# A change to a kernel

A Trainium2 kernel in raw Bass. Each change is traced through the code before it is run; then its result is given, and at the end why.

## The inputs

From the reference program:

~~~python
kernel_name = 'mk_gnn_preln_d1_gnn_r8_d11a39'
_drawn_inputs = setup_inputs
def setup_inputs(seed: int=0):
    np.random.seed(seed)
    _w = jnp.asarray
    def _rec_inputs():
        import jax
        import jax.numpy as jnp
        _gk = jax.random.key(seed)
        x = -0.0005121 + 1.001 * jax.random.normal(jax.random.fold_in(_gk, 1), (6250, 64), jnp.float32)
        src = jax.random.randint(jax.random.fold_in(_gk, 2), (200000,), 0, 6250, jnp.int32)
        dst = jax.random.randint(jax.random.fold_in(_gk, 3), (200000,), 0, 6250, jnp.int32)
        _o = jnp.argsort(dst, stable=True)
        src = src[_o]
        dst = dst[_o]
        edge_type_16 = jax.random.randint(jax.random.fold_in(_gk, 12), (200000,), 0, 16, jnp.int32)
        return (x, src, dst, edge_type_16)
    x, src, dst, edge_type_16 = _rec_inputs()
    def _L0_gnn_setup():
        import jax, jax.numpy as jnp
        import numpy as np
        N_NODES = 6250
        N_EDGES = 100000
        D_IN = 64
        D_OUT = 64
        NUM_RELS = 16
        key = jax.random.key(seed)
        k1, k2, k3, k4, k5 = jax.random.split(key, 5)
        feat = jax.random.normal(k1, (N_NODES, D_IN), dtype=jnp.float32)
        weight = jax.random.normal(k2, (NUM_RELS, D_IN, D_OUT), dtype=jnp.float32) * 0.05
        src = jax.random.randint(k3, (N_EDGES,), 0, N_NODES, dtype=jnp.int32)
        dst = jax.random.randint(k4, (N_EDGES,), 0, N_NODES, dtype=jnp.int32)
        etypes = jax.random.randint(k5, (N_EDGES,), 0, NUM_RELS, dtype=jnp.int32)
        return {'feat': feat, 'weight': weight, 'src': src, 'dst': dst, 'etypes': etypes}
    _L0_gnn_all = _L0_gnn_setup()
    _L0_gnn_in = {k: v for k, v in _L0_gnn_all.items() if k in ('weight',)}
    del _L0_gnn_all
    return {'x': x, 'src': src, 'dst': dst, 'edge_type_16': edge_type_16, 'L0_gnn_weight': _L0_gnn_in['weight']}
def setup_inputs(seed=0):
    import zlib
    import numpy as np
    out = dict(_drawn_inputs(seed))
    spreads = {}
    factors = {}
    for name, (base, spread) in spreads.items():
        noise = np.random.default_rng([zlib.crc32(name.encode()), seed]).standard_normal(out[name].shape)
        drawn = base * np.exp(spread * noise) if base else spread * noise
        out[name] = jnp.asarray(drawn.astype(out[name].dtype))
    for name, factor in factors.items():
        out[name] = (out[name] * factor).astype(out[name].dtype)
    return out
~~~

## The kernel

This version passes the check below. Parts that the changes do not touch are left out, as marked.

~~~python
import itertools
from contextlib import ExitStack
import numpy as np
import concourse.bass as bass
import concourse.mybir as mybir
F32 = mybir.dt.float32
F16 = mybir.dt.float16
BF16 = mybir.dt.bfloat16
I32 = mybir.dt.int32
ALU = mybir.AluOpType
ACT = mybir.ActivationFunctionType
AX = mybir.AxisListType.X
P = 128
EPS = 1e-5
BANK = 512
def spread(t, n):
    return t.rearrange("p (m o) -> p m o", o=1).to_broadcast([t.shape[0], t.shape[1], n])
def repeat(t, n):
    return t.rearrange("p (o m) -> p o m", o=1).to_broadcast([t.shape[0], n, t.shape[1]])
def gnn_program(nc, x, src, dst, etype, weight, out):
    N, D = x.shape
    E = src.shape[0]
    R = weight.shape[0]
    NT = -(-N // P)
    NLAST = N - (NT - 1) * P
# ... lines 26 to 36 stand in the diff
    S_END = NS * SEDGE
    PJ, PW, PRING, PHOTS = 6, 32, 8, 6
    PEDGE = PJ * P
    NP = -(-(E - S_END) // PEDGE)
    PREST = E - S_END - (NP - 1) * PEDGE
    PFIRST = (PEDGE - PREST) // P
    PSKIP = PEDGE - PREST - PFIRST * P
    tiles_of = lambda m: range(PFIRST if m == NP - 1 else 0, PJ)
    rows_of = lambda m, j: slice(PSKIP if m == NP - 1 and j == PFIRST else 0, P)
    BCR = 2
    PAIRS = -(-NT // 2)
    TRING = 3
    NFULL = N // NT
    NODD = N - NFULL * NT
# ... lines 51 to 80 stand in the diff
        return (k - 1) // 5 + 1 if k < T_PIECES and (k - 1) % 5 == 0 and (k - 1) // 5 + 1 < PAIRS else None
    def product(k):
        i = (k - 1) // 5
# ... lines 84 to 86 left out
    EREM = E - (ET - 1) * P
    EB = -(-ET // P)
    GST = 8
# ... lines 90 to 94 left out
    PALL = sum(len(tiles_of(m)) for m in range(NP))
    before = lambda m: m * PJ
    marks, starts, now = [], [], 0.0
    for i, (n, c) in enumerate(STREAM):
        if c == 0:
            starts.append(now)
        now += 0.1
# ... lines 102 to 108 stand in the diff
            for b in banks_of(last_n, last_c):
# ... lines 110 to 116 stand in the diff
        if n >= 2 and n % 2 == 0 and c == weigh_at[n]:
# ... lines 118 to 129 stand in the diff
    batches = [[m for m in range(NP) if batch[m] == k] for k in range(NPR // 2 + 1)]
    adds_of = lambda k: GR * (k >= 1) + len(batches[k])
    added_by = lambda k: sum(adds_of(i) for i in range(k + 1))
    def target_bank(k):
        return ps[(7, 5)[k % 2]]
# ... lines 135 to 141 stand in the diff
        return max((v for v in range(max(0, u - 3), u) if gather_bank(v) == gather_bank(u)), default=-1)
    table = nc.dram_tensor("table", [NT * P * R, D], F32).ap()
    rel_dram = nc.dram_tensor("rel_dram", [NPR * SQ, P], F16).ap()
    ctx = ExitStack()
    sb = lambda name, shape, dt=F32: ctx.enter_context(nc.sbuf_tensor(name, shape, dt))
    sem = lambda name: ctx.enter_context(nc.semaphore(name))
    with ctx:
        x_sb = sb("x_sb", [P, NT, D])
        h_sb = sb("h_sb", [P, NT, D])
        res = h_sb
        parts = sb("parts", [P, NT, ROW], BF16)
        w_cat = sb("w_cat", [P, R, D])
        ident = sb("ident", [P, P])
# ... lines 155 to 165 stand in the diff
        iota_key = sb("iota_key", [P, R * SW], F16)
        iota_slot = sb("iota_slot", [P, P], F16)
        iota_range = sb("iota_range", [P, SQ], F16)
        iota_win = sb("iota_win", [P, PW])
        node_id = sb("node_id", [P, SK])
        tri = sb("tri", [P, P], F16)
        ones = sb("ones", [P, P], F16)
# ... lines 173 to 175 left out
        excess = sb("excess", [P, 3])
# ... lines 177 to 188 left out
        at = 0
# ... lines 190 to 199 left out
        g_nat = {name: u1[:, i * EB * P:(i + 1) * EB * P] for i, name in enumerate(("src", "typ", "dst", "row", "dstf"))}
# ... lines 201 to 207 left out
        agg = u2[:, a0:a0 + GR * KEYS].rearrange("p (s c) -> p s c", s=GR)
        a0 += GR * KEYS
        slot_hot = u2[:, a0:a0 + PT * CAP // 2].bitcast(F16).rearrange("p (c z) -> p c z", z=CAP)
# ... lines 211 to 219 left out
        ps = [ctx.enter_context(nc.psum_tensor(f"ps{i}", [P, BANK], F32)) for i in range(8)]
# ... lines 221 to 223 left out
        s_w, s_wc = sem("s_w"), sem("s_wc")
        s_id, s_const, s_acc0 = sem("s_id"), sem("s_const"), sem("s_acc0")
        s_src_s, s_typ_s, s_dst_s, s_src_p, s_typ_p, s_dst_p = (
            sem(f"s_{n}") for n in ("src_s", "typ_s", "dst_s", "src_p", "typ_p", "dst_p"))
        s_ln, s_cent, s_sq0, s_sq, s_var, s_std, s_h = (sem(f"s_{n}") for n in ("ln", "cent", "sq0", "sq", "var", "std", "h"))
        s_ix, s_base_s, s_base_p, s_row_s, s_row_p = (sem(f"s_{n}") for n in ("ix", "base_s", "base_p", "row_s", "row_p"))
        s_nat_q, s_nat_k, s_nat_p, s_turn_s, s_turned_s = (sem(f"s_{n}") for n in ("nat_q", "nat_k", "nat_p", "turn_s", "turned_s"))
        s_excess, s_excessT, s_flag = sem("s_excess"), sem("s_excessT"), sem("s_flag")
        s_rest, s_mid, s_split = sem("s_rest"), sem("s_mid"), sem("s_split")
        s_tpc, s_tev = sem("s_tpc"), sem("s_tev")
        s_tw = [sem(f"s_tw{k}") for k in range(TRING)]
        s_ranges, s_ranked, s_slots, s_vals, s_z, s_zev, s_relT, s_relrow = (
# ... lines 236 to 241 stand in the diff
        s_hotp, s_sump, s_mid_fl = sem("s_hotp"), sem("s_sump"), sem("s_mid_fl")
        s_over = sem("s_over")
        s_done, s_oT, s_half, s_res = sem("s_done"), sem("s_oT"), sem("s_half"), sem("s_res")
        s_out = [sem("s_out_sp"), sem("s_out_act")]
        s_gpad, s_gld, s_gprep, s_gT, s_gE = (sem(f"s_{n}") for n in ("gpad", "gld", "gprep", "gT", "gE"))
        s_gix, s_goh, s_gmm, s_gadd = (sem(f"s_{n}") for n in ("gix", "goh", "gmm", "gadd"))
        s_gg = [sem(f"s_gg{k}") for k in range(GST)]
# ... lines 249 to 339 left out
        def _(pool):
# ... lines 341 to 358 left out
            for c in (1, 2):
                a, b = CH[c]
                pool.wait_ge(s_cent, c + 1)
                pool.tensor_tensor(squares[:, a:b, :], centred[:, a:b, :], centred[:, a:b, :], ALU.mult).then_inc(s_sq, 1)
            for c in (0, 1):
                a, b = CH[c]
                pool.wait_ge(s_rest, c + 1)
                pool.tensor_copy(parts[:, a:b, D:2 * D], centred[:, a:b, :]).then_inc(s_mid, 1)
                pool.wait_ge(s_mid, c + 1)
                pool.tensor_tensor(parts[:, a:b, 2 * D:], centred[:, a:b, :], parts[:, a:b, D:2 * D], ALU.subtract).then_inc(s_split, 1)
            pool.wait_ge(s_split, 2)
            pool.wait_ge(s_rest, 4)
            for k in range(8):
                width = (NT * P + PW) // 8
                pool.memset(accT[:, k * width:(k + 1) * width], 0.0).then_inc(s_acc0, 1)
# ... lines 374 to 391 stand in the diff
                    pool.memset(g_nat[name][:, :], 0.0).then_inc(s_gpad, 1)
                pool.wait_ge(s_gE, len(gbanks))
                def gather(s, tiles):
                    pool.wait_ge(s_gix, s + 1)
                    pool.nop(nofuse=True)
                    for k in range(tiles):
                        rows = EREM if tiles < GST and k == tiles - 1 else P
                        pool.indirect_dma_start(
                            out=g_msg[0:rows, k, :], out_offset=None, in_=table,
                            in_offset=bass.IndirectOffsetOnAxis(ap=g_idx[0:rows, k:k + 1], axis=0),
# ... lines 402 to 407 left out
        def _(act):
# ... lines 409 to 411 left out
            for arr, name, s in ((src, "src_p", s_src_p), (etype, "typ_p", s_typ_p), (dst, "dst_p", s_dst_p)):
                there = arr[S_END:S_END + (NP - 1) * PEDGE].rearrange("(s f) -> s f", s=NP - 1)
                for low, high in ((0, PEVEN), (PEVEN, NP - 1)):
                    act.dma_start(nat[name][low:high, :].bitcast(I32), there[low:high, :]).then_inc(s, 16)
                act.dma_start(nat[name][NP - 1:NP, :].bitcast(I32), arr[E - PEDGE:E].rearrange("(s f) -> s f", s=1)).then_inc(s, 16)
# ... lines 417 to 421 left out
                act.wait_ge(s_var, c + 1)
                act.activation(stat_std[:, a:b], stat_var[:, a:b], ACT.Sqrt).then_inc(s_std, 1)
            def take_turned(n):
# ... lines 425 to 431 stand in the diff
                if k >= T_PIECES:
                    r = k - T_PIECES
                    there, a, b = (row_idx, key_p)[r // 2], r % 2 * (PJ // 2), (PJ // 2, PJ)[r % 2]
                    act.copy(there[:, a:b, :], piece_bank(k)[:, 0:(b - a) * NP].rearrange("p (j s) -> p j s", s=NP)).then_inc(s_tev, 1)
                elif turns(k) is not None:
                    i = turns(k)
                    act.copy(hT[0:D * blocks_of(i), i % 2, :], piece_bank(k)[0:D * blocks_of(i), 0:P]).then_inc(s_tev, 1)
                else:
                    i, j = product(k)
                    n = blocks_of(i)
                    if j == 0 and i >= TRING:
                        act.wait_ge(s_tw[i % TRING], 16 * (i // TRING))
                    half, t = j // n, j % n
# ... lines 445 to 451 stand in the diff
                if g >= 3:
                    act.wait_ge(s_khot, (g - 2) * SQ)
                    act.wait_ge(s_relT, g - 2)
                act.copy(z_sb[:, g % 3, :, :].rearrange("p v q -> p (v q)"), ps[6][:, 0:2 * SQ]).then_inc(s_zev, 1)
            def take_rel(g):
                act.wait_ge(s_relT, g + 1)
# ... lines 458 to 463 stand in the diff
                for j in range(5):
                    take_piece(1 + 5 * i + j)
# ... lines 466 to 478 left out
            def take_messages(n, c):
                for b in banks_of(n, c):
                    u = n * GB + b
                    act.wait_ge(s_gat, u + 1)
                    if u >= MB:
                        last_n, last_b = divmod(u - MB, GB)
                        act.wait_ge(s_agg, last_n * SQ + min(2 * last_b + 2, SQ))
                    width = min(2, SQ - 2 * b)
                    act.copy(msg_s[:, u % MB, 0:width, :].rearrange("p q c -> p (q c)"),
                             ps[gather_bank(u)][:, 0:width * ROW]).then_inc(s_gev, 1)
            def take_sums(n):
                act.wait_ge(s_agg, (n + 1) * SQ)
                g = n // 2
                if g >= 1:
                    act.wait_ge(s_fl, g)
                for a in range(2):
# ... lines 495 to 510 stand in the diff
                    act.wait_ge(s_gT, n + 1)
                    act.copy(g_row[:, a * P:b * P], ps[n % 4][:, 0:(b - a) * P])
                    act.copy(g_key[:, a * P:b * P], ps[4 + n % 4][:, 0:(b - a) * P]).then_inc(s_gE, 1)
# ... lines 514 to 516 left out
        def _(dve):
            steps = [0]
            def step(ins):
                steps[0] += 1
                ins.then_inc(s_ix, 1)
                dve.wait_ge(s_ix, steps[0])
# ... lines 523 to 569 left out
            dve.tensor_scalar(base_s[0:NS, :], min_s[0:NS, :], 0.0, float(N), ALU.max, ALU.min).then_inc(s_base_s, 1)
# ... lines 571 to 573 left out
            dve.scalar_tensor_tensor(dst_s, typ_s.bitcast(I32), float(SW), dst_s, ALU.mult, ALU.add).then_inc(s_nat_k, 1)
            def gathered_indices():
                src_p, typ_p, dst_p = (nat[n][0:NP, :] for n in ("src_p", "typ_p", "dst_p"))
                dve.wait_ge(s_dst_p, 48)
                dve.tensor_reduce(min_p[0:NP, :], dst_p.bitcast(I32), AX, ALU.min)
                step(dve.tensor_reduce(max_p[0:NP, :], dst_p.bitcast(I32), AX, ALU.max))
                dve.tensor_scalar(base_p[0:NP, :], min_p[0:NP, :], 0.0, float(N), ALU.max, ALU.min).then_inc(s_base_p, 1)
# ... lines 581 to 587 stand in the diff
                if g == 0:
                    dve.wait_ge(s_const, 8)
                    dve.wait_ge(s_turned_s, 2)
# ... lines 591 to 615 stand in the diff
            sort_ranges(0)
            variance(1)
            variance(2)
# ... lines 619 to 625 stand in the diff
            split(2)
            a, b = CH[2]
# ... lines 628 to 634 stand in the diff
                dve.wait_ge(s_bc[b], 16 * (n // BCR + 1))
                if part >= HRING:
                    last_n, last_c = divmod(part - HRING, len(HCH))
                    dve.wait_ge(s_gat, GB * last_n + -(-HCH[last_c][1] // 2))
                for k in range(SK):
                    there = min(high, (NT - k + SK - 1) // SK)
                    last = dve.tensor_scalar(hot[:, part % HRING, k, 0:(there - low) * P], bc[:, b, low * P:there * P],
                                             node_id[:, k:k + 1], None, ALU.is_equal)
                last.then_inc(s_hot, 1)
            def key_hots(n, low, high):
                dve.wait_ge(s_zev, n + 1)
                for q in range(low, high):
                    v = n * SQ + q
                    if v >= KR:
                        dve.wait_ge(s_agg, v - KR + 1)
                    dve.tensor_scalar(khot[:, v % KR, :], iota_key[:, :], z_sb[:, n % 3, 1, q:q + 1], None, ALU.is_equal).then_inc(s_khot, 1)
# ... lines 651 to 659 left out
            def add_sums(k):
# ... lines 661 to 670 left out
                _, bases = nc.values_load_multi_w_load_instructions(
# ... lines 672 to 674 left out
                if batches[k]:
                    dve.wait_ge(s_sump, batches[k][-1] + 1)
                for i, base in enumerate(bases):
                    add(slice(0, P), base, SW, slice(i * SW, (i + 1) * SW))
                if batches[k]:
                    if batches[k][0] == 0:
                        dve.wait_ge(s_row_p, 16)
                    _, bases = nc.values_load_multi_w_load_instructions(
                        base_row[0:1, NS + batches[k][0]:NS + batches[k][-1] + 1], engines=[dve.engine], min_val=0, max_val=N,
                        skip_runtime_bounds_check_because="the bases are clamped to it where they are made")
                    for m, base in zip(batches[k], bases):
# ... lines 686 to 723 stand in the diff
                    step(dve.tensor_reduce(flag[:, :], ps[6][0:1, 0:P], AX, ALU.max))
                    dve.tensor_scalar(flag_int[:, :], flag[:, :], 0.0, None, ALU.max).then_inc(s_flag, 1)
            def last_sums(dve):
                before_last = added[0]
                add_sums(NPR // 2 - 1)
                add_sums(NPR // 2)
                all_added, added[0] = added[0], before_last
                return all_added
            def general(dve):
                dve.wait_ge(s_add, last_sums(dve))
# ... lines 734 to 740 stand in the diff
                    dve.tensor_copy(g_idx[:, :], g_row[:, bass.ts(s, GST)]).then_inc(s_gix, 1)
                    for w in range(NT):
                        u = s * NT + w
                        step_key = spread(g_key[:, bass.ts(s, GST)], P)
                        dve.scalar_tensor_tensor(g_hot[:, :, :], step_key, float(-w * P), repeat(iota_slot[:, :], GST),
                                                 ALU.add, ALU.is_equal).then_inc(s_goh, 1)
                        dve.wait_ge(s_gmm, u + 1)
                        here = accT[0:D, w * P:(w + 1) * P]
                        dve.tensor_tensor(here, here, ps[0][0:D, 0:P], ALU.add).then_inc(s_gadd, 1)
# ... lines 750 to 752 left out
            for g, (a, b) in enumerate(out_groups):
                dve.wait_ge(s_oT, g + 1)
                for half in range(2):
                    for i in range(a, b, OB // 2):
# ... lines 757 to 761 left out
                        last = dve.tensor_tensor(res[:, i:i + n, :], bank[:, :, half, :], other, ALU.add)
# ... lines 763 to 766 left out
        def _(pe):
            pe.wait_ge(s_id, 2)
            pe.wait_ge(s_wc, 1)
            def piece(k):
# ... lines 771 to 781 left out
                elif turns(k) is not None:
# ... lines 783 to 787 left out
                    last = pe.transpose(bank[0:n * D, 0:P], h_sb[:, 2 * i:2 * i + n, :].rearrange("p t d -> p (t d)"), ident[:, :])
                else:
# ... lines 790 to 793 left out
                    last = pe.matmul(bank[:, :], hT[t * D:(t + 1) * D, i % 2, :],
                                     w_cat[t * D:(t + 1) * D, half * R // 2:(half + 1) * R // 2, :].rearrange("i r o -> i (r o)"),
                                     start=True, stop=True)
                last.then_inc(s_tpc, 1)
            def turn_s(n):
# ... lines 799 to 801 left out
                for j in range(a, b):
                    last = pe.transpose(ps[6 + n % 2][:, (j - a) * NS:(j - a + 1) * NS],
                                        nat[name][0:NS, j * P:(j + 1) * P], ident[0:NS, 0:NS])
                last.then_inc(s_turn_s, 1)
# ... lines 806 to 811 stand in the diff
                    pe.wait_ge(s_turned_s, 6)
                    pe.wait_ge(s_const, 8)
# ... lines 814 to 819 stand in the diff
                for j in range(SJ - 1):
                    n = SJ - 1 - j
                    earlier = of[:, :, j:j + 1, :].to_broadcast([P, 2, n, SQ])
                    last = pe.matmul(to[:, :, j + 1:, :], ones[:, :], earlier, start=False, stop=j == SJ - 2)
                last.then_inc(s_ranked, 1)
            def sort_permute(g):
                pe.wait_ge(s_slots, g + 1)
                pe.wait_ge(s_vals, g + 1)
                for j in range(SJ):
                    for a in range(2):
# ... lines 830 to 835 stand in the diff
            piece(0)
            for i in range(EARLY):
# ... lines 838 to 847 left out
                if i == 3:
                    sort_ranks(0)
# ... lines 850 to 857 stand in the diff
                    pe.wait_ge(s_tev, PIECES)
                for q in ranges_of(n, c):
                    u = n * GB + q // 2
                    part = len(HCH) * n + (q >= HCH[1][0])
                    at = q - HCH[part % 2][0]
# ... lines 863 to 872 left out
                    for t in blocks:
                        last = pe.matmul(there, hot[:, part % HRING, t - q * SK, at * P:(at + 1) * P], parts[:, t, :],
# ... lines 875 to 877 left out
            def sum_sorted(n, c):
                if n >= 1 and c == 0:
                    pe.wait_ge(s_aev, 2 * n)
                def sums(q, part, half):
                    u, v = n * GB + q // 2, n * SQ + q
                    for a in range(2):
                        rows = slice(a * CAP, (a + 1) * CAP)
                        last = pe.matmul(ps[3 + a][half * D:(half + 1) * D, :], msg_s[rows, u % MB, q % 2, part * D:(part + 1) * D],
# ... lines 886 to 888 left out
                for b in banks_of(n, c):
                    both = range(2 * b, min(2 * b + 2, SQ))
                    pe.wait_ge(s_gev, n * GB + b + 1)
# ... lines 892 to 895 left out
                    for q in both:
                        sums(q, 2, q % 2).then_inc(s_agg, 1)
            def weigh(g):
                k = g + 1
# ... lines 900 to 911 stand in the diff
                pe.wait_ge(s_gp[m % PRING], 16 * fetched(m))
                if added_by(batch[m] - 2) > 0:
                    pe.wait_ge(s_add, added_by(batch[m] - 2))
                tiles = tiles_of(m)
                for j in tiles:
                    rows, half = rows_of(m, j), j % 2
                    last = pe.matmul(target_bank(batch[m])[half * D:(half + 1) * D, sum_place(m)], msg_p[rows, m % PRING, j, :],
                                     hot_p[rows, m % PHOTS, j, :], start=j < tiles[0] + 2, stop=j >= PJ - 2)
                last.then_inc(s_sump, 1)
# ... lines 921 to 939 stand in the diff
                    weigh(n // 2 - 1)
                if n == NPR - 2 and c == 1:
                    turn_excess()
            sum_sorted(*STREAM[-1])
            weigh(NGR - 1)
            def general(pe):
                pe.wait_ge(s_gprep, 1)
                for n, (a, b) in enumerate(gbanks):
                    for name, bank in (("row", ps[n % 4]), ("dstf", ps[4 + n % 4])):
                        for k in range(a, b):
                            last = pe.transpose(bank[:, (k - a) * P:(k - a + 1) * P], g_nat[name][:, k * P:(k + 1) * P], ident[:, :])
                    last.then_inc(s_gT, 1)
                pe.wait_ge(s_gE, len(gbanks))
                def supertile(s, tiles):
# ... lines 954 to 956 left out
                    with pe.Fori(0, NT) as w:
                        pe.wait_ge(s_goh, s * NT + w + 1)
                        for k in range(tiles):
                            rows = EREM if tiles < GST and k == tiles - 1 else P
# ... lines 961 to 987 left out
~~~

## The check

Each version is built for the chip and then run in the instruction-level simulator with its race detector on. The run must end, and the outputs must be finite and agree with the reference within bounds. A version can fail by a data race, a semaphore race, a deadlock, NaN or inf, wrong values, a read of memory that it has not written, or a refusal by the build. The simulator fills memory that was never written with NaN and refuses most reads of bytes that still belong to an earlier tile. The race detector takes semaphore waits and drains, with what follows from them, as order. Queue order serves between TensorE's matmuls and transposes, except in the row-tile case below; on another engine it does not order a compute instruction's write after an earlier compute instruction's read, whatever the distance. It also counts as data races, when nothing orders them, two engines on one PSUM bank and 32-partition quadrant, reads included; two matmuls from different row tiles of one tiling mode into one bank and quadrant; and two Pool instructions in which different Q7 cores both read or both write the same 16 partitions, the cores being counted from each operand's start partition. A wait on an engine's compute instruction covers its earlier compute instructions. Most reads of SBUF or PSUM bytes last written under another tensor's name are refused, padding included.

## Change 1, to the kernel above

~~~diff
--- before.py
+++ after.py
@@ -26,11 +26,12 @@
     ROW = 3 * D
     RD = R * D
     assert 2 * D == P and RD == 2 * BANK
-    NS, SJ, SQ, SK, SW, GR = 128, 7, 25, 2, 32, 4
+    NS, SJ, SQ, SK, SW, GR = 128, 7, 17, 3, 32, 4
     CAP = P // 2
+    XC = P // GR
     NPR, PT = NS // 2, 2 * SJ
     NGR = NS // GR
-    KR, HCH, GB, MB = 28, ((0, 13), (13, SQ)), -(-SQ // 2), 9
+    KR, HCH, GB, MB = 22, ((0, 9), (9, SQ)), -(-SQ // 2), 9
     HPART, HRING = max(high - low for low, high in HCH), 3
     SEDGE = SJ * P
     KEYS = R * SW
@@ -51,30 +52,32 @@
     EVEN, PEVEN = NFULL // 16 * 16, (NP - 1) // 16 * 16
     assert NS % GR == 0 and SQ * SK >= NT and NP <= P and NS <= P and NFULL == P - 1 and PSKIP in (0, 32, 64, 96)
     ROUND = 1.5 * 2.0 ** 23
-    EARLY, SLOTS = 13, 35
+    EARLY, SLOTS = 16, 50
     T_PIECES = 1 + 5 * (PAIRS - 1) + 2 * (NT - 2 * (PAIRS - 1))
     PIECES = T_PIECES + 4
     E_PIECES = 1 + 5 * EARLY
     T_PAIRS = -(-(PIECES - E_PIECES) // SLOTS)
-    CHUNKS = [((0, 2), (2, 4), (4, 6), (6, 8), (8, 10), (10, 12), (12, GB)) if n < T_PAIRS else
-              ((0, 3), (3, 6), (6, 9), (9, 11), (11, GB)) for n in range(NPR)]
+    CHUNKS = [((0, 2), (2, 4), (4, 6), (6, 8), (8, GB)) if n < T_PAIRS else ((0, 3), (3, 6), (6, GB)) for n in range(NPR)]
     STREAM = [(n, c) for n in range(NPR) for c in range(len(CHUNKS[n]))]
-    weigh_at = [2 if n >= T_PAIRS else 4 for n in range(NPR)]
-    sum_at = (0, 0, 3, 4)
-    def sort_pair(n, c, ahead, first, table, rest):
+    weigh_at = [1 if n >= T_PAIRS else 4 for n in range(NPR)]
+    sum_at = (0, 0, 1, 2)
+    def sort_pair(n, c, ahead, first, rest):
         if n == 0:
             return first.get(c)
-        return n + ahead if n + ahead < NPR and c == (table if n < T_PAIRS else rest) else None
-    permuted = lambda n, c: sort_pair(n, c, 2, {0: 1, 3: 2}, 1, 0)
-    turned = lambda n, c: sort_pair(n, c, 2, {1: 1, 4: 2}, 3, 1)
-    ranked = lambda n, c: sort_pair(n, c, 3, {2: 2, 5: 3}, 5, 2)
+        return n + ahead if n + ahead < NPR and c == rest else None
+    permuted = lambda n, c: sort_pair(n, c, 2, {0: 1, 2: 2}, 0)
+    turned = lambda n, c: sort_pair(n, c, 2, {1: 1, 3: 2}, 1)
+    spilled = lambda n, c: sort_pair(n, c, 2, {4: 2}, 2)
+    ranked = lambda n, c: sort_pair(n, c, 3, {4: 3}, 2)
+    spilled_late = lambda n, c: 1 if (n, c) == (0, 1) else None
+    ranked_early = lambda n, c: 2 if (n, c) == (0, 2) else None
     def banks_of(n, c):
         return range(*CHUNKS[n][c])
     def ranges_of(n, c):
         a, b = CHUNKS[n][c]
         return range(2 * a, min(2 * b, SQ))
     def pieces(n, c, some):
-        return [k for k in (E_PIECES + SLOTS * n + 5 * c + r for r in some) if n < T_PAIRS and k < PIECES]
+        return [k for k in (E_PIECES + SLOTS * n + 10 * c + r for r in some) if n < T_PAIRS and k < PIECES]
     def turns(k):
         if k == 0:
             return 0
@@ -102,7 +105,7 @@
         for b in banks_of(n, c):
             now += 0.082 * SK * min(2, SQ - 2 * b)
             marks.append((now, "gat", n * GB + b + 1))
-        now += 0.5 * len(pieces(n, c, range(5)))
+        now += 0.5 * len(pieces(n, c, range(10)))
         if i:
             now += 0.14
             last_n, last_c = STREAM[i - 1]
@@ -110,7 +113,7 @@
                 now += 0.214 * (3 if 2 * b + 1 < SQ else 2)
                 marks.append((now, "agg", last_n * SQ + min(2 * b + 2, SQ)))
         now += 0.72 * (c == 0 and n > T_PAIRS)
-        for us, job, which in ((0.32, permuted, "z"), (0.13, turned, "relT"), (0.7, ranked, "ranked")):
+        for us, job, which in ((0.32, permuted, "z"), (0.43, turned, "relT"), (0.3, spilled, "xz"), (0.6, ranked, "ranked")):
             if job(n, c) is not None:
                 now += us
                 marks.append((now, which, job(n, c) + 1))
@@ -118,12 +121,22 @@
             marks += [(now + 0.95, "mid", n // 2), (now + 1.9, "fl", n // 2)]
             now += 1.9
     starts.append(now)
-    FIRST, LAST, LANDED = starts[T_PAIRS] - 6.0, now - 24.0, 5.0
-    def fetch_time(tile):
-        return FIRST + (LAST - FIRST) * tile / PALL
-    def fetch_mark(tile):
-        return max(mark for mark in marks if mark[0] <= fetch_time(tile))[1:]
-    place = [min(n for n in range(NPR) if starts[n] >= fetch_time(before(m) + len(tiles_of(m))) + LANDED or n == NPR - 1)
+    FIRST, LAST, LANDED, LEAST = starts[T_PAIRS] - 6.0, now - 24.0, 5.0, 1.1
+    marks.sort()
+    FETCHES = PALL + NGR
+    fetches, tile_time = [], []
+    due = 0.0
+    for i in range(FETCHES):
+        at = FIRST + (LAST - FIRST) * i / FETCHES
+        four = i - len(tile_time)
+        spills = four < NGR and starts[2 * four + 1] <= at or len(tile_time) == PALL
+        at = max(at, starts[2 * four + 1]) if spills else at
+        mark = min((mark for mark in marks if mark[0] >= due), default=marks[-1], key=lambda mark: abs(mark[0] - at))
+        due = mark[0] + LEAST
+        fetches.append((mark, four if spills else None))
+        if not spills:
+            tile_time.append(at)
+    place = [min(n for n in range(NPR) if starts[n] >= tile_time[before(m) + len(tiles_of(m)) - 1] + 1.4 + LANDED or n == NPR - 1)
              for m in range(NP)]
     sums_in = [[m for m in range(NP) if place[m] == n] for n in range(NPR)]
     batch = [place[m] // 2 for m in range(NP)]
@@ -135,7 +148,7 @@
     def sum_place(m):
         at = GR * SW + batches[batch[m]].index(m) * PW
         return slice(at, at + PW)
-    assert GR * SW + max(len(ms) for ms in batches) * PW <= BANK and max(len(ms) for ms in sums_in) <= len(sum_at)
+    assert GR == 4 and GR * SW + max(len(ms) for ms in batches) * PW <= BANK and max(len(ms) for ms in sums_in) <= len(sum_at)
     def gather_bank(u):
         return u % 2 if u < T_PAIRS * GB else (u - T_PAIRS * GB) % 3
     def gather_before(u):
@@ -155,11 +168,20 @@
         hT = sb("hT", [P, 2, P])
         row_idx = sb("row_idx", [P, PJ, NP], I32)
         key_p = sb("key_p", [P, PJ, NP])
-        qid_t = sb("qid_t", [P, NS, SJ], F16)
-        vals = sb("vals", [P, NS, SJ, 2], F16)
+        vals = sb("vals", [P, NS, SJ, 4], F16)
         ranges = sb("ranges", [P, PT, SQ], F16)
         ranks = sb("ranks", [P, PT, SQ])
-        rank = sb("rank", [P, NPR, PT])
+        rank = sb("rank", [P, PT])
+        spill_mask = sb("spill_mask", [P, PT], F16)
+        spill_rank = sb("spill_rank", [P, NPR, PT])
+        spill_hot = sb("spill_hot", [P, PT, XC], F16)
+        spill_z = sb("spill_z", [P, 2, 4])
+        spill_coef = sb("spill_coef", [P, 2, 4])
+        spill_terms = sb("spill_terms", [P, 2, 4])
+        spill_sum = sb("spill_sum", [P, 2])
+        spill_row = sb("spill_row", [P, 2], I32)
+        msg_x = sb("msg_x", [P, 2, D])
+        win_x = sb("win_x", [P, 2, SW])
         spreadv = sb("spreadv", [P, PT, 2, SQ], F16)
         z_sb = sb("z_sb", [P, 3, 2, SQ])
         rel_row = sb("rel_row", [SQ, 2, P], F16)
@@ -236,6 +258,8 @@
             sem(f"s_{n}") for n in ("ranges", "ranked", "slots", "vals", "z", "zev", "relT", "relrow"))
         s_rel = [sem(f"s_rel{k}") for k in range(2)]
         s_bc = [sem(f"s_bc{k}") for k in range(BCR)]
+        s_mask, s_srank, s_shot, s_xz, s_xzev, s_xwin = (sem(f"s_{n}") for n in ("mask", "srank", "shot", "xz", "xzev", "xwin"))
+        s_gx = [sem(f"s_gx{k}") for k in range(2)]
         s_hot, s_khot, s_gat, s_gev, s_agg, s_aev, s_fl, s_add = (
             sem(f"s_{n}") for n in ("hot", "khot", "gat", "gev", "agg", "aev", "fl", "add"))
         s_gp = [sem(f"s_gp{k}") for k in range(PRING)]
@@ -374,18 +398,36 @@
             for k in range(TRING):
                 pool.wait_ge(s_tw[k], 16 * t_writes(k))
             pool.wait_ge(s_tev, PIECES)
-            done = {"gat": s_gat, "agg": s_agg, "z": s_z, "relT": s_relT, "ranked": s_ranked, "mid": s_mid_fl, "fl": s_fl}
+            done = {"gat": s_gat, "agg": s_agg, "z": s_z, "relT": s_relT, "ranked": s_ranked, "mid": s_mid_fl, "fl": s_fl,
+                    "xz": s_xz}
+            def fetch_at_mark():
+                (_, which, count), x = fetches.pop(0)
+                pool.wait_ge(done[which], count)
+                return x
+            def fetch_spilled():
+                w = fetch_at_mark()
+                b = w % 2
+                pool.wait_ge(s_xwin, w + 1)
+                if w >= 2:
+                    pool.wait_ge(s_fl, w - 1)
+                pool.indirect_dma_start(
+                    out=msg_x[:, b, :], out_offset=None, in_=table,
+                    in_offset=bass.IndirectOffsetOnAxis(ap=spill_row[:, b:b + 1], axis=0),
+                ).then_inc(s_gx[b], 16)
             for m in range(NP):
                 b = m % PRING
                 if m >= PRING:
                     pool.wait_ge(s_sump, m - PRING + 1)
                 for j in tiles_of(m):
-                    which, count = fetch_mark(before(m) + j - tiles_of(m)[0])
-                    pool.wait_ge(done[which], count)
+                    while fetches[0][1] is not None:
+                        fetch_spilled()
+                    fetch_at_mark()
                     pool.indirect_dma_start(
                         out=msg_p[:, b, j, :], out_offset=None, in_=table,
                         in_offset=bass.IndirectOffsetOnAxis(ap=row_idx[:, j, m:m + 1], axis=0),
                     ).then_inc(s_gp[b], 16)
+            while fetches:
+                fetch_spilled()
             def general(pool):
                 pool.wait_ge(s_over, 1)
                 for name in ("src", "typ", "dst"):
@@ -425,7 +467,7 @@
                 which, a, b = n // 2, n % 2 * 4, (4, SJ)[n % 2]
                 act.wait_ge(s_turn_s, n + 1)
                 seen = ps[6 + n % 2][:, 0:(b - a) * NS].rearrange("p (j s) -> p s j", s=NS)
-                to = qid_t[:, :, a:b] if which == 0 else vals[:, :, a:b, which - 1]
+                to = vals[:, :, a:b, (0, 1, 3)[which]]
                 act.copy(to, seen).then_inc(s_turned_s, 1)
             def take_piece(k):
                 act.wait_ge(s_tpc, k + 1)
@@ -445,7 +487,7 @@
                     act.copy(t_out[:, i % TRING, t, half * BANK:(half + 1) * BANK], piece_bank(k)[:, :]).then_inc(s_tev, 1)
                     if j == 2 * n - 1:
                         act.wait_ge(s_tev, k + 1)
-                        rows = table[:, :].rearrange("(p t r) d -> p t (r d)", t=NT, r=R)[:, 2 * i:2 * i + n, :]
+                        rows = table[:, :].rearrange("(t p r) d -> p t (r d)", t=NT, r=R)[:, 2 * i:2 * i + n, :]
                         act.dma_start(rows, t_out[:, i % TRING, 0:n, :]).then_inc(s_tw[i % TRING], 16)
             def take_z(g):
                 act.wait_ge(s_z, g + 1)
@@ -458,6 +500,12 @@
                 if g >= 2:
                     act.wait_ge(s_rel[g % 2], 16 * (g // 2))
                 act.copy(rel_row[:, g % 2, :], ps[6][0:SQ, 0:P]).then_inc(s_relrow, 1)
+            def take_spilled(g):
+                act.wait_ge(s_xz, g + 1)
+                w = g // 2
+                if w >= 2:
+                    act.wait_ge(s_xwin, w - 1)
+                act.copy(spill_z[:, w % 2, :], ps[6][:, 480:484]).then_inc(s_xzev, 1)
             take_std(0)
             take_piece(0)
             for i in range(EARLY):
@@ -495,16 +543,20 @@
                     act.copy(agg[:, n % 2 * 2 + a, :], ps[3 + a][:, :]).then_inc(s_aev, 1)
             for n, c in STREAM:
                 take_messages(n, c)
-                for k in pieces(n, c, (0, 1, 2)):
+                for k in pieces(n, c, range(6)):
                     take_piece(k)
+                if turned(n, c):
+                    take_rel(turned(n, c))
+                if spilled(n, c) and spilled(n, c) % 2 == 1:
+                    take_spilled(spilled(n, c))
                 if c == 0 and n >= 1:
                     take_sums(n - 1)
-                for k in pieces(n, c, (3, 4)):
+                for k in pieces(n, c, range(6, 10)):
                     take_piece(k)
                 if permuted(n, c):
                     take_z(permuted(n, c))
-                if turned(n, c):
-                    take_rel(turned(n, c))
+                if spilled_late(n, c):
+                    take_spilled(spilled_late(n, c))
             take_sums(NPR - 1)
             def general(act):
                 for n, (a, b) in enumerate(gbanks):
@@ -581,7 +633,10 @@
                 dve.scalar_tensor_tensor(excess[0:NP, 1:2], max_p[0:NP, :], float(1 - PW), min_p[0:NP, :], ALU.add, ALU.subtract)
                 dve.wait_ge(s_src_p, 48)
                 dve.wait_ge(s_typ_p, 48)
-                dve.scalar_tensor_tensor(typ_p, src_p.bitcast(I32), float(R), typ_p.bitcast(I32), ALU.mult, ALU.add)
+                step(dve.scalar_tensor_tensor(typ_p, src_p.bitcast(I32), float(P * R), typ_p.bitcast(I32), ALU.mult, ALU.add))
+                step(dve.tensor_scalar(src_p, src_p.bitcast(I32), float(NT // 2), 1.0 / NT, ALU.subtract, ALU.mult))
+                step(dve.tensor_scalar(src_p, src_p, ROUND, ROUND, ALU.add, ALU.subtract))
+                dve.scalar_tensor_tensor(typ_p, src_p, float(R - NT * P * R), typ_p, ALU.mult, ALU.add)
                 step(dve.tensor_scalar(dst_p, dst_p.bitcast(I32), min_p[0:NP, :], None, ALU.subtract))
                 dve.nop(nofuse=True).then_inc(s_nat_p, 1)
             def sort_ranges(g):
@@ -591,25 +646,48 @@
                 else:
                     dve.wait_ge(s_vals, g)
                     dve.wait_ge(s_ranked, g)
-                qids = qid_t[:, 2 * g:2 * g + 2, :].rearrange("p s j -> p (s j)")
-                dve.tensor_tensor(ranges[:, :, :], spread(qids, SQ), repeat(iota_range[:, :], PT), ALU.is_equal).then_inc(s_ranges, 1)
+                qids = vals[:, 2 * g:2 * g + 2, :, 0:1].rearrange("p s j v -> p (s j) v").to_broadcast([P, PT, SQ])
+                dve.tensor_tensor(ranges[:, :, :], qids, repeat(iota_range[:, :], PT), ALU.is_equal).then_inc(s_ranges, 1)
             def sort_slots(g):
                 dve.wait_ge(s_ranked, g + 1)
                 dve.wait_ge(s_ranges, g + 1)
                 step(dve.tensor_tensor(ranks[:, :, :], ps[6][:, 0:PT * SQ].rearrange("p (c q) -> p c q", q=SQ), ranges[:, :, :],
                                        ALU.mult))
-                step(dve.tensor_reduce(rank[:, g, :], ranks[:, :, :], AX, ALU.add))
+                step(dve.tensor_reduce(rank[:, :], ranks[:, :, :], AX, ALU.add))
                 if g >= 1:
                     dve.wait_ge(s_z, g)
-                dve.tensor_tensor(slot_hot[:, :, :], repeat(iota_slot[:, 0:CAP], PT), spread(rank[:, g, :], CAP),
+                    dve.wait_ge(s_srank, g)
+                dve.tensor_tensor(slot_hot[:, :, :], repeat(iota_slot[:, 0:CAP], PT), spread(rank[:, :], CAP),
                                   ALU.is_equal).then_inc(s_slots, 1)
+                dve.tensor_scalar(spill_mask[:, :], rank[:, :], float(CAP), None, ALU.is_ge).then_inc(s_mask, 1)
+            def sort_spilled(g):
+                dve.wait_ge(s_srank, g + 1)
+                dve.wait_ge(s_relrow, g + 1)
+                dve.wait_ge(s_mask, g + 1)
+                step(dve.scalar_tensor_tensor(spill_rank[:, g, :], ps[6][:, 448:448 + PT], 1.0, spill_mask[:, :], ALU.add, ALU.mult))
+                if g >= 1:
+                    dve.wait_ge(s_xz, g)
+                dve.tensor_tensor(spill_hot[:, :, :], repeat(iota_slot[:, 1:XC + 1], PT), spread(spill_rank[:, g, :], XC),
+                                  ALU.is_equal).then_inc(s_shot, 1)
+            def spilled_rows(w):
+                b = w % 2
+                dve.wait_ge(s_xzev, w + 1)
+                z = spill_z[:, b, :].rearrange("p (o v) -> p o v", o=1).to_broadcast([P, 2, 4])
+                step(dve.tensor_tensor(spill_terms[:, :, :], z, spill_coef[:, :, :], ALU.mult))
+                if w >= 2:
+                    dve.wait_ge(s_gx[b], 16 * (w // 2))
+                    dve.wait_ge(s_fl, w - 1)
+                step(dve.tensor_reduce(spill_sum[:, :], spill_terms[:, :, :], AX, ALU.add))
+                dve.tensor_copy(spill_row[:, b:b + 1], spill_sum[:, 0:1])
+                step(dve.tensor_scalar(win_x[:, b, :], iota_win[:, :], spill_sum[:, 1:2], -1.0, ALU.subtract, ALU.is_equal))
+                dve.nop(nofuse=True).then_inc(s_xwin, 1)
             def sort_values(g):
                 if g == 0:
                     dve.wait_ge(s_turned_s, 6)
                 else:
                     dve.wait_ge(s_z, g)
                 each = ranges[:, :, :].rearrange("p c (o q) -> p c o q", o=1).to_broadcast([P, PT, 2, SQ])
-                mine = vals[:, 2 * g:2 * g + 2, :, :].rearrange("p s j (v o) -> p (s j) v o", o=1)
+                mine = vals[:, 2 * g:2 * g + 2, :, 1::2].rearrange("p s j (v o) -> p (s j) v o", o=1)
                 dve.tensor_tensor(spreadv[:, :, :, :], each, mine.to_broadcast([P, PT, 2, SQ]), ALU.mult).then_inc(s_vals, 1)
             centre(1)
             centre(2)
@@ -619,7 +697,15 @@
             sort_slots(0)
             sort_values(0)
             sort_ranges(1)
+            relation = vals[:, :, :, 2:3].rearrange("p s j v -> p (s j v)")
+            step(dve.tensor_scalar(relation, vals[:, :, :, 3:4].rearrange("p s j v -> p (s j v)"), (SW + 1) / 2, 1.0 / SW,
+                                   ALU.subtract, ALU.mult))
+            dve.tensor_scalar(relation, relation, ROUND, ROUND, ALU.add, ALU.subtract)
+            for i, coefs in enumerate(((SK * P * R, R, 1, 0), (0, 0, -SW, 1))):
+                for v, coef in enumerate(coefs):
+                    last = dve.memset(spill_coef[:, i, v:v + 1], float(coef))
             split(0)
+            sort_spilled(0)
             normalise(1)
             normalise(2)
             split(1)
@@ -628,7 +714,7 @@
             dve.wait_ge(s_rest, 3)
             step(dve.tensor_copy(parts[:, a:b, D:2 * D], centred[:, a:b, :]))
             dve.tensor_tensor(parts[:, a:b, 2 * D:], centred[:, a:b, :], parts[:, a:b, D:2 * D], ALU.subtract).then_inc(s_rest, 1)
-            KFIRST = 13
+            KEYS_AT = (0, 5, 11, SQ)
             added = [0]
             def source_hots(n, c):
                 b, part, (low, high) = n % BCR, len(HCH) * n + c, HCH[c]
@@ -686,38 +772,46 @@
                         add(slice(0 if len(tiles_of(m)) > 1 else tiles_of(m)[0] % 2 * D, P), base, PW, sum_place(m))
             dve.wait_ge(s_turn_s, 6)
             source_hots(0, 0)
+            key_hots(0, 0, 6)
             source_hots(0, 1)
-            key_hots(0, 0, 6)
             sort_slots(1)
             sort_values(1)
             sort_ranges(2)
-            key_hots(0, 6, 16)
+            key_hots(0, 6, SQ)
+            sort_spilled(1)
+            spilled_rows(0)
             sort_slots(2)
             sort_values(2)
             sort_ranges(3)
-            key_hots(0, 16, SQ)
+            gathered_indices()
             for n in range(NPR):
-                if n + 1 < NPR:
+                ahead, sorting = n + 1 < NPR, n >= 1 and n + 2 < NPR
+                if sorting:
+                    sort_slots(n + 2)
+                    sort_values(n + 2)
+                    if n + 3 < NPR:
+                        sort_ranges(n + 3)
+                if ahead:
                     source_hots(n + 1, 0)
                 if n % 2 == 0 and n >= 4:
                     add_sums(n // 2 - 1)
-                if n + 1 < NPR:
-                    key_hots(n + 1, 0, KFIRST)
-                if n + 3 < NPR:
-                    sort_slots(n + 3)
-                    sort_values(n + 3)
-                if n + 4 < NPR:
-                    sort_ranges(n + 4)
-                for m in sums_in[n + 1] if n + 1 < NPR else ():
+                if ahead:
+                    key_hots(n + 1, KEYS_AT[0], KEYS_AT[1])
+                if n + 2 < NPR:
+                    sort_spilled(n + 2)
+                if ahead:
+                    source_hots(n + 1, 1)
+                for m in sums_in[n + 1] if ahead else ():
                     gathered_hots(m)
-                if n + 1 < NPR:
-                    source_hots(n + 1, 1)
-                    key_hots(n + 1, KFIRST, SQ)
-                if n == 0:
-                    gathered_indices()
-                if n == NPR - 4:
-                    step(dve.tensor_reduce(excess[:, 2:3], rank[:, :, :].rearrange("p n c -> p (n c)"), AX, ALU.max))
-                    step(dve.tensor_scalar(excess[:, 2:3], excess[:, 2:3], float(1 - CAP), None, ALU.add))
+                if ahead:
+                    key_hots(n + 1, KEYS_AT[1], KEYS_AT[2])
+                if n % 2 == 1 and n + 2 < NPR:
+                    spilled_rows((n + 1) // 2)
+                if ahead:
+                    key_hots(n + 1, KEYS_AT[2], KEYS_AT[3])
+                if n == NPR - 3:
+                    step(dve.tensor_reduce(excess[:, 2:3], spill_rank[:, :, :].rearrange("p n c -> p (n c)"), AX, ALU.max))
+                    step(dve.tensor_scalar(excess[:, 2:3], excess[:, 2:3], float(-XC), None, ALU.add))
                     dve.tensor_reduce(excess_max[:, :], excess[:, :], AX, ALU.max).then_inc(s_excess, 1)
                 if n == NPR - 2:
                     dve.wait_ge(s_excessT, 1)
@@ -734,7 +828,11 @@
                 step(dve.memset(accT[:, :], 0.0))
                 dve.nop(nofuse=True).then_inc(s_over, 1)
                 dve.wait_ge(s_gld, 16 * 9)
-                dve.scalar_tensor_tensor(g_nat["row"], g_nat["src"].bitcast(I32), float(R), g_nat["typ"].bitcast(I32), ALU.mult, ALU.add)
+                step(dve.scalar_tensor_tensor(g_nat["row"], g_nat["src"].bitcast(I32), float(P * R), g_nat["typ"].bitcast(I32),
+                                              ALU.mult, ALU.add))
+                step(dve.tensor_scalar(g_nat["src"], g_nat["src"].bitcast(I32), float(NT // 2), 1.0 / NT, ALU.subtract, ALU.mult))
+                step(dve.tensor_scalar(g_nat["src"], g_nat["src"], ROUND, ROUND, ALU.add, ALU.subtract))
+                step(dve.scalar_tensor_tensor(g_nat["row"], g_nat["src"], float(R - NT * P * R), g_nat["row"], ALU.mult, ALU.add))
                 dve.tensor_copy(g_nat["dstf"], g_nat["dst"].bitcast(I32)).then_inc(s_gprep, 1)
                 dve.wait_ge(s_gE, len(gbanks))
                 with dve.Fori(0, GS + 1) as s:
@@ -806,6 +904,7 @@
             def turn_excess():
                 pe.wait_ge(s_excess, 1)
                 pe.wait_ge(s_relrow, NPR)
+                pe.wait_ge(s_xzev, NGR)
                 pe.transpose(ps[6][0:1, 0:P], excess_max[:, :], ident[:, :]).then_inc(s_excessT, 1)
             def sort_ranks(g):
                 if g == 0:
@@ -814,6 +913,8 @@
                 pe.wait_ge(s_ranges, g + 1)
                 if g >= 1:
                     pe.wait_ge(s_relrow, g)
+                if g >= 2:
+                    pe.wait_ge(s_xzev, g // 2)
                 pe.matmul(ps[6][:, 0:PT * SQ], tri[:, :], ranges[:, :, :].rearrange("p c q -> p (c q)"), start=True, stop=False)
                 to = ps[6][:, 0:PT * SQ].rearrange("p (s j q) -> p s j q", s=2, j=SJ)
                 of = ranges[:, :, :].rearrange("p (s j) q -> p s j q", j=SJ)
@@ -830,6 +931,28 @@
                         last = pe.matmul(ps[6][a * CAP:(a + 1) * CAP, 0:2 * SQ], slot_hot[:, a * SJ + j, :],
                                          spreadv[:, a * SJ + j, :, :].rearrange("p v q -> p (v q)"), start=j == 0, stop=j == SJ - 1)
                 last.then_inc(s_z, 1)
+            def rank_spilled(g):
+                pe.wait_ge(s_zev, g + 1)
+                pe.wait_ge(s_mask, g + 1)
+                pe.matmul(ps[6][:, 448:448 + PT], tri[:, :], spill_mask[:, :], start=True, stop=False)
+                to = ps[6][:, 448:448 + PT].rearrange("p (s j) -> p s j", j=SJ)
+                of = spill_mask[:, :].rearrange("p (s j) -> p s j", j=SJ)
+                for j in range(SJ - 1):
+                    n = SJ - 1 - j
+                    last = pe.matmul(to[:, :, j + 1:], ones[:, :], of[:, :, j:j + 1].to_broadcast([P, 2, n]), start=False,
+                                     stop=j == SJ - 2)
+                last.then_inc(s_srank, 1)
+            def permute_spilled(g):
+                pe.wait_ge(s_shot, g + 1)
+                pe.wait_ge(s_relrow, g + 1)
+                if g >= 2:
+                    pe.wait_ge(s_xzev, g // 2)
+                for j in range(SJ):
+                    for a in range(2):
+                        at = (g % 2 * 2 + a) * XC
+                        last = pe.matmul(ps[6][at:at + XC, 480:484], spill_hot[:, a * SJ + j, :], vals[:, 2 * g + a, j, :],
+                                         start=j == 0, stop=j == SJ - 1)
+                last.then_inc(s_xz, 1)
             def sort_turn(g):
                 pe.wait_ge(s_zev, g + 1)
                 pe.transpose(ps[6][0:SQ, 0:P], z_sb[:, g % 3, 0, :], ident[:, :]).then_inc(s_relT, 1)
@@ -850,8 +973,11 @@
                 if i == 5:
                     sort_permute(0)
                 if i == 6:
+                    rank_spilled(0)
                     sort_turn(0)
-                if i == 7:
+                if i == 8:
+                    permute_spilled(0)
+                if i == 9:
                     sort_ranks(1)
             def gather(n, c):
                 if n == T_PAIRS and c == 0:
@@ -900,12 +1026,18 @@
                 pe.wait_ge(s_aev, (g + 1) * GR)
                 if added_by(k - 2) > 0:
                     pe.wait_ge(s_add, added_by(k - 2))
+                pe.wait_ge(s_gx[g % 2], 16 * (g // 2 + 1))
+                pe.wait_ge(s_xwin, g + 1)
                 for r in range(R):
                     half, first = r % 2, r < 2
                     last = pe.matmul(target_bank(k)[half * D:(half + 1) * D, 0:GR * SW], w_cat[:, r, :], agg[:, :, r * SW:(r + 1) * SW],
                                      start=first, stop=r >= R - 2)
                     if r == R // 2 - 1:
                         last.then_inc(s_mid_fl, 1)
+                        for i in range(GR):
+                            rows = slice(i * XC, (i + 1) * XC)
+                            pe.matmul(target_bank(k)[0:D, i * SW:(i + 1) * SW], msg_x[rows, g % 2, :], win_x[rows, g % 2, :],
+                                      start=False, stop=False)
                 last.then_inc(s_fl, 1)
             def sum_gathered(m):
                 pe.wait_ge(s_hotp, m + 1)
@@ -921,19 +1053,26 @@
             pe.wait_ge(s_tev, E_PIECES)
             for i, (n, c) in enumerate(STREAM):
                 gather(n, c)
-                for k in pieces(n, c, (0, 1, 2)):
+                for k in pieces(n, c, range(6)):
                     piece(k)
+                if turned(n, c):
+                    rank_spilled(turned(n, c))
+                    sort_turn(turned(n, c))
+                if spilled(n, c):
+                    permute_spilled(spilled(n, c))
+                if ranked_early(n, c):
+                    sort_ranks(ranked_early(n, c))
                 if i:
                     sum_sorted(*STREAM[i - 1])
-                for k in pieces(n, c, (3, 4)):
+                for k in pieces(n, c, range(6, 10)):
                     piece(k)
                 for m, at in zip(sums_in[n], sum_at):
                     if c == at:
                         sum_gathered(m)
                 if permuted(n, c):
                     sort_permute(permuted(n, c))
-                if turned(n, c):
-                    sort_turn(turned(n, c))
+                if spilled_late(n, c):
+                    permute_spilled(spilled_late(n, c))
                 if ranked(n, c):
                     sort_ranks(ranked(n, c))
                 if n >= 2 and n % 2 == 0 and c == weigh_at[n]:
~~~

### Trace

1. Hunks in order.
 - Constants: SQ 25→17, SK 2→3, new XC = 32, KR 22, HCH split at 9.
 - Schedule: EARLY 16, SLOTS 50, ten pieces per chunk, new `spilled`, `spilled_late`, `ranked_early`.
 - Marks: "xz" added, and `fetches` interleaves tile fetches with NGR = 32 spill fetches.
 - SBUF: `qid_t` folds into `vals[..., 4]`, `rank` becomes [P, PT], and the spill_* buffers, `msg_x`, `win_x` are new.
 - Semaphores: s_mask, s_srank, s_shot, s_xz, s_xzev, s_xwin, s_gx[2].
 - Pool: `fetch_spilled`. ACT: `take_spilled`, table rows regrouped as (t p r).
 - DVE: row formula, `sort_spilled`, `spilled_rows`, `relation`, reordered main loop.
 - PE: `rank_spilled` (ps[6] 448:462), `permute_spilled` (ps[6] 480:484), four added matmuls in `weigh`.

2. Constants. N = 6250 gives NT = 49, and SQ*SK = 51 >= 49. PAIRS = 25, T_PIECES = 1+120+2 = 123, PIECES = 127, E_PIECES = 81, T_PAIRS = ceil(46/50) = 1. Pair 0 has five chunks, the others three. Pieces 81..126 fall in chunks 0..4 of pair 0. PT*SQ = 14*17 = 238 columns, below 448 and 480, all inside one 512-column bank. The asserts printed hold.

3. Is single-buffered `rank` overwritten while read? `sort_slots(g)` opens with `step(dve.tensor_tensor(ranks...))`, whose wait covers the earlier slot_hot and mask instructions that read `rank`. After that the reduce writes it. `spill_mask` is read by PE in `rank_spilled(g-1)`; `dve.wait_ge(s_srank, g)` precedes the new write. Both orders hold.

4. `vals`: the qid plane 0, source plane 1 and key plane 3 come from ACT by `(0, 1, 3)[which]`, six increments of s_turned_s. Plane 2 has no ACT writer. It is written by `relation` on DVE, after `sort_values(0)` waited for `s_turned_s, 6`. PE reads all four planes in `permute_spilled(0)` after `pe.wait_ge(s_shot, 1)`, and s_shot comes from a later DVE instruction than the relation rounding. So no unwritten plane is read. The first relation op is stepped before the second reads it.

5. Values. Row = qid*SK*P*R + slot*R + relation matches the (t p r) table, t = 3*qid + k, slot = k*128 + p. Natural rows: src*P*R + t*(R - NT*P*R), t = round((src-24)/49), which equals floor(src/49): p = src - 49t is multiplied by... the expression is P*R*(src - NT*t) + R*t. With src = NT*p' + t', p' = floor(src/NT), this is t'*P*R + p'*R. That agrees with the table when node = p*NT + t, as NFULL = N // NT = 127 suggests; the load of x is left out. Largest value about 49*2048 = 100352, exact in fp32.

6. Spill window: coefs (0, 0, -32, 1) give key - 32*relation, 1..32 for a real edge, 0 for an empty slot. `iota - sum == -1` picks column sum-1. An empty slot hits none and fetches row 0, a finite row. No NaN arises from it.

7. ps[6] bits and order. `rank_spilled(g)` waits s_zev g+1, so z has been copied. `sort_spilled` waits s_relrow before reading 448:462, so DVE does not meet `sort_turn` or ACT's `take_rel` on that bank. `permute_spilled(g)` waits s_shot g+1, so DVE's read is over. Its outputs go to quadrant (g%2*2+a), 32 partitions each, with start on j = 0 in each quadrant; columns 480:484 of the even pair keep their data while later groups write 0:238 or 448:462. `take_spilled(1)` reads them after s_xz 2, and `sort_ranks(2)` waits `s_xzev, 1`. The bank conflict question closes there. All those matmuls have 128 contraction rows, so no row tiles differ.

8. Deadlock in pair 0? DVE: hots, key_hots 0..6, sort_slots(1) (ranked 2, at i == 9), key_hots to 17 (v <= 16 < KR = 22), sort_spilled(1) needs s_srank 2, from PE chunk (0,1). That chunk needs z of pair 1, permuted at (0,0), and zev 2 from ACT at (0,0). `permute_spilled(1)` is late in (0,1), ACT's copy late in (0,1), then `spilled_rows(0)`. `sort_ranks(2)` at (0,2) needs xzev 1 and ranges 3, both earlier. `permute_spilled(2)` at (0,4) needs sort_spilled(2), in DVE trip n = 0 after key_hots(1, 0, 5) (v up to 21, no ring wait). No cycle.

9. Middle and end. `weigh(0)` at (2,1) needs s_xwin 1 and s_gx[0] 16. The spill-0 fetch is placed near starts[1], an earlier mark. `weigh(1)` at (4,1) needs `spilled_rows(1)`, in trip n = 1. Spill 31 is placed near starts[63], before the closing weigh(31). Unseen add code does not bear on this.

10. `msg_x` and `win_x` rings: slot w%2 is reused after `s_fl, w - 1`, which follows weigh(w-2). `spill_row` reuse waits `s_gx[b], 16 * (w // 2)`. Reads and writes are ordered.

11. The added matmuls in `weigh`:
`rows = slice(i * XC, (i + 1) * XC)`
`pe.matmul(target_bank(k)[0:D, i * SW:(i + 1) * SW], msg_x[rows, g % 2, :], win_x[rows, g % 2, :], start=False, stop=False)`.
For g = 0, k = 1: target_bank(1) = ps[5]. i = 0 uses partitions 0:32, row tile 0, writes ps[5] partitions 0:64, columns 0:32. i = 1 uses partitions 32:64, row tile 32, writes partitions 0:64, columns 32:64. i = 2 and 3 take row tiles 64 and 96. All four have 32 rows by 64 columns, one tiling mode, and all write quadrants 0 and 1 of the same bank.
Does queue order help? The Trainium skill's PSUM page states that two TensorE writes from different row tiles of one tiling mode into one bank and quadrant collide, and that disjoint columns do not separate a bank. Its TensorE page has such tiles overlapping, starts about 4 ns apart.
Is there a wait between them? The loop body is the matmul alone, with no semaphore, and the waits on s_gx and s_xwin lie before the whole r loop. Nothing orders i = 0 against i = 1.

12. Contrast: `sum_sorted` also splits rows, at a*CAP, but sends each half to its own bank `ps[3 + a]`. The r-loop matmuls of `weigh` use all 128 rows and are no row-tile pair. Only the four new ones conflict.

13. Weighing. The orders on SBUF rings and ps[6] close by named waits, and no cycle or value error appears in the printed lines. The row-tile conflict in `weigh` is met at the first call, weigh(0) in pair 2, on every schedule and every input, before any output exists. The forecast is a data race in PSUM bank 5 between the spill matmuls of i = 0 and i = 1.

Verdict before the run: it fails with a data race (chance of passing: 5 in 100).

### Result

The version failed with a data race.

~~~text
PsumBankConflict: PSUM bank conflict (core 0): PE WRITE(ps5) and the earlier PE WRITE(ps5) both use PSUM bank 5, partitions 0-31, and nothing orders them: the earlier instruction is PE instruction #746 and engine PE is only synchronized with PE instructions through #675. PSUM collision: two Tensor Engine matmuls from different row tiles (stationary operands at SBUF partitions 0 and 32, tiling mode 32x64) write the same PSUM bank quadrant (partitions 0-63 and 0-63) without ordering. The PE array runs different row tiles of one tiling mode concurrently; on trn2 this is NRT error 1004 (PSUM_COLLISION) at 4 or more fp32 columns per matmul and silently wrong sums at 1-2 columns.
Prior Instruction I-15120 :  PE Matmult out=[dt.float32@ps5_set:[[512, 64], [1, 32]]] in=[dt.float32@win_x_set:[[64, 32], [1, 32]], dt.float32@msg_x_set:[[128, 32], [1, 64]]] start_tensor_calc=False stop_tensor_calc=False tile_size=(32, 64) tile_position=(0, 0) 
Current Instruction I-15121 :  PE Matmult out=[dt.float32@ps5_set+32:[[512, 64], [1, 32]]] in=[dt.float32@win_x_set+2048:[[64, 32], [1, 32]], dt.float32@msg_x_set+4096:[[128, 32], [1, 64]]] start_tensor_calc=False stop_tensor_calc=False tile_size=(32, 64) tile_position=(32, 0) 
~~~

## Trying a fix

Step 11 found it: PE instruction #746 is the spill matmul of i = 0, tile position (0, 0), and I-15121 is that of i = 1, at (32, 0), both into ps5. Each needs completion of its predecessor, which a counted wait on a new semaphore supplies without more SBUF.

~~~diff
--- before.py
+++ after.py
@@ -260,4 +260,5 @@
         s_bc = [sem(f"s_bc{k}") for k in range(BCR)]
         s_mask, s_srank, s_shot, s_xz, s_xzev, s_xwin = (sem(f"s_{n}") for n in ("mask", "srank", "shot", "xz", "xzev", "xwin"))
+        s_xsum = sem("s_xsum")
         s_gx = [sem(f"s_gx{k}") for k in range(2)]
         s_hot, s_khot, s_gat, s_gev, s_agg, s_aev, s_fl, s_add = (
@@ -1038,5 +1039,6 @@
                             rows = slice(i * XC, (i + 1) * XC)
                             pe.matmul(target_bank(k)[0:D, i * SW:(i + 1) * SW], msg_x[rows, g % 2, :], win_x[rows, g % 2, :],
-                                      start=False, stop=False)
+                                      start=False, stop=False).then_inc(s_xsum, 1)
+                            pe.wait_ge(s_xsum, g * GR + i + 1)
                 last.then_inc(s_fl, 1)
             def sum_gathered(m):
~~~

Each spill matmul now completes before the next row tile starts. The target g * GR + i + 1 equals the increments issued so far, so PE always meets it, and only PE raises this semaphore. One more semaphore is taken and no SBUF. The accumulation flags are unchanged. The remaining risk is a second fault in the new spill path or its fetch schedule, which the first stop at weigh(0) hid. Chance of passing: 83 in 100.

The patched version deadlocked.

~~~text
DeadlockException: Deadlock detected!
simulate(): machine quiescent with 29 timeline(s) still parked — deadlock:
  Core 0: PE waits for PL, PL waits for PE.
  The program has branches, so an instruction said to be still to come may never run.
  Core 0: PE is stuck at I-15553 (Matmult, kernel.py:1052): s_gp4 (Sem175) is 48 and must be >= 96. PL I-591 (DMACopy, kernel.py:426) would add 16, but comes 1 instruction after I-590, where PL is stuck; 80 more instructions would add to it.
  Core 0: PL is stuck at I-590 (RegisterMove, just before kernel.py:426): s_z (Sem146) is 6 and must be >= 7. PE I-15574 (Matmult, kernel.py:932) would add 1, but comes 20 instructions after I-15553, where PE is stuck; 57 more instructions would add to it.
[cut]
~~~

### A second try, on top of the first

The row-tile fault is gone; a deadlock that it hid shows now. PE is in sum_gathered(4) at (4, 0): s_gp4 is 48 of 96, so three of six tiles have arrived. PL holds the fourth, tile 27, at mark s_z >= 7, which sort_permute(6) raises only later in (4, 0). place goes by the planned tile_time, but the mark goes by `due = mark[0] + LEAST`. Taking the next mark at least 1.1 on gives some 8 per odd pair of 12.8, or 1.6 each, against a planned pitch near 1.21 (699 fetches). Delays add up: this fetch is planned near 29 after starts[1] and marked near 43, past starts[4]. Repair must bound the delay; admitting marks from the planned time on does so and leaves place, its asserts and LEAST.

~~~diff
--- before.py
+++ after.py
@@ -132,5 +132,5 @@
         spills = four < NGR and starts[2 * four + 1] <= at or len(tile_time) == PALL
         at = max(at, starts[2 * four + 1]) if spills else at
-        mark = min((mark for mark in marks if mark[0] >= due), default=marks[-1], key=lambda mark: abs(mark[0] - at))
+        mark = min((mark for mark in marks if mark[0] >= min(due, at)), default=marks[-1], key=lambda mark: abs(mark[0] - at))
         due = mark[0] + LEAST
         fetches.append((mark, four if spills else None))
~~~

No fetch is now marked later than the first mark at or after its planned time. The widest gap there, about 3.8 in pair 0, is below the 6.4 that place allows, so each mark precedes its sum in PE's order. Marks may repeat, which only makes a wait already met. The final spill fetch stays near starts[63], ahead of weigh(31). Later pairs and the final checks have not yet run, so another hidden fault remains the main risk. Chance of passing: 77 in 100.

The patched version passed the check.

The run confirms the two patches together, not on a chip. They cure both faults: each new row tile waits for its predecessor, and fetches no longer drift from plan. The wait after i = 3 is more order than the rule asks. Given up are the overlap of the four tiles and the 1.1 spacing for late fetches. The `due = mark[0] + LEAST` line is another place to mend, untested.

## Why change 1 failed

The deciding rule is in the Trainium skill's PSUM page: queue order does not separate row tiles of one mode in one bank and quadrant. Before the change, the matmuls of `weigh` took all 128 rows.

A second rule decides the later stop. A fetch must not wait for a mark that PE reaches only after the sum that needs the fetch. The old `fetch_mark` took the latest mark at or before the planned time, so no delay could build up while `place` went by that same time.

A chip would be harmed by the first fault: the PSUM page measures error 1004 at 4 or more fp32 columns per matmul, and these have 32. The second is a cycle of semaphore waits, which would hang a chip as well. This kernel on a chip: not run.

The trace in hindsight. The forecast was right, by the right cause. Step 11 decided it, and step 12 rightly set `ps[3 + a]` apart.

Step 5 is false in "Largest value about 49*2048 = 100352". That bounds the final row; the intermediate src*P*R reaches 6249*2048 = 12797952, still below 2^24 and so exact.

Step 13 is false in "no cycle or value error appears in the printed lines". The fetch schedule is printed, and the run after the first patch met a cycle from it between PE and Pool in pair 4. Step 9 is false in "Spill 31 is placed near starts[63]". With `LEAST`, only some 17 fetches get marks of their own per two pairs, so well over a hundred of the 699 fall to the default `marks[-1]`, late in pair 63, and spill 31 is among them. That mark is still ahead of weigh(31), and the second patch brings the fetch back near starts[63]; it does not "stay" there, as that try says. The step did not compute how the same spacing delays the tile fetches.

Steps 5 and 6 lean on left-out lines for the node layout, the key range and `iota_win`. The patched version's pass settles these only for itself, in the simulator.

To carry over. When a change adds matmuls on partition slices of their operands, list each one's start partition, output bank and quadrants; different row tiles of one mode that write one bank and quadrant need an order beyond the queue, even on disjoint columns. When it also spaces out waits by a minimum, add up the delays and compare them with the point where the results are needed.
